# A change to a kernel

A Trainium2 kernel in raw Bass. Each change is traced through the code before it is run; then its result is given, and at the end why.

## The inputs

From the reference program:

~~~python
kernel_name = 'mk_seq_preln_d2_jaxref_r8_327f8a'
~~~

The reference program's inputs, by name, type and shape:

~~~text
L0_attn_h: float32 [4, 1024, 128]
L0_attn_W0: float32 [128, 384]
L0_attn_W1: float32 [128, 384]
L0_ffn_router_w: float32 [128, 8]
L0_ffn_router_b: float32 [8]
L0_ffn_W1: float32 [8, 128, 512]
L0_ffn_b1: float32 [8, 512]
L0_ffn_W2: float32 [8, 512, 128]
L0_ffn_b2: float32 [8, 128]
L1_attn_rms1_w: float32 [128]
L1_attn_rms2_w: float32 [128]
L1_attn_in_proj_w: float32 [512, 128]
L1_attn_conv_w: float32 [256, 4]
L1_attn_conv_b: float32 [256]
L1_attn_x_proj_w: float32 [40, 256]
L1_attn_dt_proj_w: float32 [256, 8]
L1_attn_dt_proj_b: float32 [256]
L1_attn_A_log: float32 [256, 16]
L1_attn_D_skip: float32 [256]
L1_attn_out_proj_w: float32 [128, 256]
L1_attn_fc1_w: float32 [256, 128]
L1_attn_fc1_b: float32 [256]
L1_attn_fc2_w: float32 [256, 256]
L1_attn_fc2_b: float32 [256]
L1_attn_fc3_w: float32 [128, 256]
L1_attn_fc3_b: float32 [128]
L1_ffn_wqkv: float32 [2, 128, 1536]
L1_ffn_q_scale: float32 [2, 64]
L1_ffn_k_scale: float32 [2, 64]
L1_ffn_wo: float32 [2, 512, 128]
L1_ffn_ln_g: float32 [2, 128]
L1_ffn_ln_b: float32 [2, 128]
L1_ffn_w1: float32 [2, 128, 682]
L1_ffn_b1: float32 [2, 682]
L1_ffn_w2: float32 [2, 341, 128]
L1_ffn_b2: float32 [2, 128]
~~~

## The kernel

This version passes the check below. Parts that the changes do not touch are left out, as marked.

~~~python
from collections import namedtuple
from contextlib import ExitStack
import numpy as np
import concourse.bass as bass
from concourse import mybir
F32 = mybir.dt.float32
BF16 = mybir.dt.bfloat16
U32 = mybir.dt.uint32
ACT = mybir.ActivationFunctionType
ALU = mybir.AluOpType
AX_X = mybir.AxisListType.X
P = 128
SEQS = 4
T = 1024
CH = 512
CHUNKS = T // CH
ALL = SEQS * T
EPS_LN = 1e-5
EPS_RMS = 1e-6
PRIME = 2
def done(t):
    return t + 1 + PRIME
# ... lines 23 to 36 left out
def semaphores(ctx, nc, stage, names):
    made = [nc.alloc_semaphore(f"{stage}_{n}") for n in names.split()]
# ... lines 39 to 51 left out
def layer_norm(nc, mem, name, source, into, shifted=False, rms_into=None, loads=(), arriving=None):
    centre, mean = mem["centre"], mem["mean"]
    AHEAD = 4
# ... lines 55 to 58 left out
    with ExitStack() as ctx:
        def sb(what, shape):
            return ctx.enter_context(nc.sbuf_tensor(f"{name}_{what}", shape, F32))
        kinds = 1 if rms_into is None else 2
        square = sb("square", [P, AHEAD, CH])
        log = sb("log", [P, AHEAD, kinds, CH])
        rstd = sb("rstd", [P, AHEAD, kinds, CH])
        hs = sb("shifted", [P, SEQS, 1 + T]) if shifted else None
        bank = [ctx.enter_context(nc.psum_tensor(f"{name}_bank{n}", [P, CH], F32)) for n in range(8)]
        loaded, moved, centred, squared, variance, logged, rooted, through = semaphores(
# ... lines 69 to 156 left out
def return_and_norm(ctx, nc, mem, name, bank, source, into, rms_into):
    centre, mean, ident = mem["centre"], mem["mean"], mem["ident"]
    returned = mem["returned"]
    RING = 4
    CHUNKS_IN = ALL // CH
    square = mem["u"][:, 0, 0:ALL // 2].rearrange("p (n c) -> p n c", n=RING)
    log = mem["u"][:, 1].rearrange("p (n k c) -> p n k c", n=RING, k=2)
    rstd = mem["z"][:, 0].rearrange("p (n k c) -> p n k c", n=RING, k=2)
    back, added, centred, squared, variance, logged, rooted, through = semaphores(
# ... lines 166 to 227 left out
def min_gru(ctx, nc, mem, dram):
    x = mem["x"]
    LAYERS = ((0, 0), (1, 2))
    def sb(name, shape, dt=F32):
        return ctx.enter_context(nc.sbuf_tensor(f"gru_{name}", shape, dt))
# ... lines 233 to 237 left out
    cand, update, keep, gate, value, scan, mix = (
        of.rearrange("p (l k c) -> p l k c", l=2, k=2) for of in (
            mem["u"][:, 0, 0:ALL // 2], mem["u"][:, 0, ALL // 2:], mem["u"][:, 1, 0:ALL // 2], mem["u"][:, 1, ALL // 2:],
            mem["z"][:, 1, 0:ALL // 2], mem["z"][:, 1, ALL // 2:], mem["dt"][:, 1, ALL // 2:]))
# ... lines 242 to 355 left out
E = 8
PARTS = 4
TOKEN_TILES = ALL // P
PER = CH // P
GROUP = 4
PAIR = 2
# ... lines 362 to 364 left out
SMALL = 10
# ... lines 366 to 368 left out
REGION = ALL + P
SPARE_BLOCKS = BLOCKS - TOKEN_TILES
def gru_and_experts(nc, mem, dram):
    with ExitStack() as ctx:
        def sb(name, shape):
            return ctx.enter_context(nc.sbuf_tensor(f"moe_{name}", shape, F32))
# ... lines 375 to 378 left out
             "edge": sb("edge", [P, E, TOKEN_TILES])}
        loads = [(w["router"][:], dram["router_w"]), (w["router_b"][:], dram["router_b"].partition_broadcast(P)),
# ... lines 381 to 392 left out
def experts(ctx, nc, mem, dram, w, loads, gru):
    x, mean, ident, centre = mem["x"], mem["mean"], mem["ident"], mem["centre"]
    LAST_CHUNK = 2 * SEQS - 1
    def sb(name, shape, dt=F32):
        return ctx.enter_context(nc.sbuf_tensor(f"moe_{name}", shape, dt))
    w1, w2, b1, b2, router, router_b, order, before, ones, index, numbers, edge = (w[name] for name in (
        "w1", "w2", "b1", "b2", "router", "router_b", "order", "before", "ones", "index", "numbers", "edge"))
    square, centred = (mem["dt"][:, 0, n * PAIR * CH:(n + 1) * PAIR * CH].rearrange("p (k c) -> p k c", k=PAIR)
                       for n in range(2))
    power = sb("power", [P, PAIR * PER])
# ... lines 403 to 452 left out
    small, later = semaphores(ctx, nc, "moe", "small later")
# ... lines 454 to 615 left out
    def _(act):
        for name in "columns act".split():
            act.sem_inc(s[name], PRIME)
        def squared(p, k):
            t = FRONTS[p][k]
            act.wait_ge(s["centred"], t + 1)
# ... lines 622 to 625 left out
            nc.scalar.activation(centred[:, t % 2], of[:], ACT.Copy).then_inc(s["squared"], 1)
        def varied(p):
# ... lines 628 to 632 left out
            nc.scalar.activation(power[:, 0:tiles(p)], of_variance(p), ACT.Ln, bias=EPS_LN).then_inc(s["varied"], 1)
# ... lines 634 to 681 left out
        for b in range(0, PAIRS):
# ... lines 683 to 685 left out
            for m in range(2 * GROUP):
                i = b * 2 * GROUP + m
                act.wait_ge(s["up"], done(i))
                act.wait_ge(s["down"], freed(i))
                for c in range(PARTS):
                    last = nc.scalar.activation(hidden[:, m % 2, c], bank[2 + m % 2][:, c * P:(c + 1) * P],
# ... lines 692 to 697 stand in the diff
        def scatter(p, k, first, last):
            t = FRONTS[p][k]
            pool.wait_ge(s["cleared_tile"], 1)
            pool.wait_ge(s["rows"], t + 1)
# ... lines 702 to 734 left out
    def _(dve):
# ... lines 736 to 741 left out
        def ready():
            dve.wait_ge(small, 16 * SMALL)
# ... lines 744 to 748 left out
        def choose(p):
# ... lines 750 to 755 left out
            nc.vector.tensor_tensor(logits, of_logits(p), rstd[:, p % 2, 0:n].unsqueeze(2).broadcast_to([P, n, E]),
                                    ALU.mult).then_inc(s["scaled"], 1)
            dve.wait_ge(s["scaled"], p + 1)
            nc.vector.tensor_tensor(logits, logits, router_b[:].unsqueeze(1).broadcast_to([P, n, E]),
                                    ALU.add).then_inc(s["biased"], 1)
# ... lines 761 to 766 left out
            nc.vector.tensor_tensor(logits, logits, order[:].unsqueeze(1).broadcast_to([P, n, E]),
                                    ALU.mult).then_inc(s["preferred"], 1)
# ... lines 769 to 810 left out
        nc.vector.tensor_tensor(further[:], filled_regions.unsqueeze(2)
                                .broadcast_to([1, E, TOKEN_TILES]), edge[0:1], ALU.is_gt).then_inc(s["fills"], 1)
        dve.wait_ge(s["fills"], 1)
        nc.vector.tensor_reduce(blocks[:], further[:], AX_X, ALU.add).then_inc(s["blocks"], 1)
# ... lines 815 to 824 left out
        nc.vector.tensor_reduce(expert_no[:], passed[:], AX_X, ALU.add).then_inc(s["expert_no"], 1)
        dve.wait_ge(s["expert_no"], 2)
        dve.wait_ge(s["shift"], 1)
        nc.vector.tensor_tensor(passed[:], passed[:], blocks[:].unsqueeze(1).broadcast_to([1, BLOCKS, E]),
                                ALU.mult).then_inc(s["shifted"], 1)
        nc.vector.tensor_scalar(expert_no[:], expert_no[:], float(E - 1), None, ALU.min
                                ).then_inc(s["clipped"], 1)
        dve.wait_ge(s["shifted"], 1)
        nc.vector.tensor_reduce(skipped[:], passed[:], AX_X, ALU.add).then_inc(s["shifted"], 1)
        dve.wait_ge(s["clipped"], 1)
        nc.vector.tensor_copy(block_expert[:], expert_no[:]).then_inc(s["block_expert"], 1)
        dve.wait_ge(s["shifted"], 2)
        nc.vector.tensor_tensor(block_start[:], skipped[:], slots_before[0:1], ALU.add).then_inc(s["start"], 1)
        dve.wait_ge(s["block_expert"], 1)
        dve.wait_ge(later, 16 * (len(loads) - SMALL))
# ... lines 840 to 858 left out
        def result(b, g):
            dve.wait_ge(s["emptied"], freed(b * 2 + g))
            dve.wait_ge(s["down"], done(b * 2 * GROUP + g * GROUP + GROUP - 1))
            nc.vector.tensor_tensor(out_rows[:, g], bank[4 + g][:].rearrange("p (j d) -> p j d", j=GROUP),
                                    b2_now[:, g * GROUP:(g + 1) * GROUP], ALU.add).then_inc(s["out"], 1)
# ... lines 864 to 875 left out
        dve.wait_ge(s["emptied"], freed(2 * PAIRS - 1))
        for of, first in ((5, 0), (4, GROUP // 2)):
            dve.wait_ge(s["down"], done(BLOCKS - GROUP + first + GROUP // 2 - 1))
            blocks_of = slice(first, first + GROUP // 2)
# ... lines 880 to 887 stand in the diff
        "centred spread_squared variance spread_logged rooted ready operands")
STATES = 16
CHUNK_STEPS = STATES
ALL_STEPS = 2 * SEQS * STATES
# ... lines 892 to 896 left out
AHEAD, BEHIND = 2, 4
def up_to(n, each=1):
    return (n + 1) * each
# ... lines 900 to 905 left out
MAMBA = (("dbc_w", "dbc_w", [P, 2, P], F32), ("out_w", "out_w", [P, 2, P], F32),
         ("rms_w", "rms1", [P, 1], F32), ("conv_w", "conv_w", [P, 2, 4], F32), ("conv_b", "conv_b", [P, 2], F32),
         ("skip", "skip", [P, 2], F32), ("a_log", "a_log", [P, 2, STATES], F32), ("dt_w", "dt_w", [P, 2 * P], F32),
         ("unit", "unit", [P, 1], F32))
def mamba_weights(ctx, nc):
    return {name: ctx.enter_context(nc.sbuf_tensor(f"ssm_{name}", shape, dt)) for name, _, shape, dt in MAMBA}
# ... lines 912 to 914 left out
def home(ctx, nc):
    return {name: ctx.enter_context(nc.sbuf_tensor(f"home_{name}", [P, 2, ALL], F32)) for name in ("dt", "u", "z")}
def mamba_and_attention(nc, mem, dram):
    ident, branch = mem["ident"], mem["branch"]
    x, mean, centre = mem["x"], mem["mean"], mem["centre"]
    RING = 4
    B_RING = 3
    C0, DA0, Y0, W0, W1 = 1, 2, 4, 6, 7
    with ExitStack() as ctx:
        ring = ExitStack()
        def kept(name, shape):
            return ctx.enter_context(nc.sbuf_tensor(f"ssm_{name}", shape, F32))
        def sb(name, shape, dt=F32):
            return ring.enter_context(nc.sbuf_tensor(f"ssm_{name}", shape, dt))
        dt, u, z = mem["dt"], mem["u"], mem["z"]
        x0 = dt[:, 0]
        in_w = dt[:, 1, 0:4 * P]
        dbc_w, out_w, rms_w, conv_w, conv_b, skip, a_log, dt_w, unit = (mem[name] for name, _, _, _ in MAMBA)
# ... lines 933 to 938 left out
        decay = sb("decay", [P, 2, STATES])
# ... lines 940 to 949 left out
        raw = [shared[:, :, k * 2 * CH:k * 2 * CH + 3 + CH] for k in range(CHUNKS)]
# ... lines 951 to 957 left out
        s = dict(zip(SSM.split(), semaphores(ctx, nc, "ssm", SSM)))
        r = dict(zip(SCAN.split(), semaphores(ctx, nc, "scan", SCAN)))
# ... lines 960 to 968 left out
        def real(i):
            return 0 <= i < ALL_STEPS
        def attended(i):
# ... lines 972 to 976 left out
        def _(sp):
            def load_b(i):
                t, n = divmod(i, STATES)
                if real(i - B_RING):
                    sp.wait_ge(r["dbu"], up_to(i - B_RING))
                    sp.wait_ge(b_loaded[i % B_RING], 16 * (i // B_RING))
                if n == 0:
                    sp.wait_ge(b_stored[t % 2], 16 * (2 + t // 2))
                sp.dma_start(b_all[:, i % B_RING], b_rows[n:n + 1, t * CH:(t + 1) * CH].partition_broadcast(P)
                             ).then_inc(b_loaded[i % B_RING], 16)
            for to, name in ((pick, "pick"), (fc1, "fc1"), (fc2, "fc2"), (rms2, "rms2"), (mlp_b, "mlp_b")):
                sp.dma_start(to[:], dram[name]).then_inc(r["weights"], 16)
            for t in range(2 * SEQS):
                sp.wait_ge(s["low"], done(t))
                sp.dma_start(b_rows[:, t * CH:(t + 1) * CH], low[0:2 * STATES, t % 2]).then_inc(b_stored[t % 2], 16)
# ... lines 992 to 1007 stand in the diff
                    a = apart_through(i - 2) - 1
                    if a >= 2:
                        sp.wait_ge(r["seen_apart"], a - 1)
# ... lines 1011 to 1015 left out
                if FROM <= i < FROM + len(loads):
                    to, of = loads[i - FROM]
                    sp.dma_start(to, of).then_inc(r["operands"], 16)
            for to, of in loads[ALL_STEPS + 2 - FROM:]:
# ... lines 1020 to 1023 left out
            for m, n in enumerate(b_loaded):
                sp.wait_ge(n, 16 * len(range(m, ALL_STEPS, B_RING)))
            for n in c_loaded:
                sp.wait_ge(n, 16 * (apart_through(ALL_STEPS - 1) // 2))
# ... lines 1028 to 1044 stand in the diff
                    t = b * 2 + k
                    pe.wait_ge(s["u"], done(t))
                    pe.wait_ge(s["rest1"], freed(t))
                    for half in range(2):
                        last = nc.tensor.matmul(bank[k][:], dbc_w[:, half], u[:, half, cols(t)],
                                                start=half == 0, stop=half == 1)
                    last.then_inc(s["dbc"], 1)
                for k in range(2):
# ... lines 1053 to 1060 left out
                    last.then_inc(s["dtraw"], 1)
# ... lines 1062 to 1064 left out
            for i in range(LAST_STEP + 1):
# ... lines 1066 to 1098 left out
                if t is not None:
# ... lines 1100 to 1102 left out
                    nc.tensor.matmul(bank[W1][:], mean[:], chunk_of(dt[:, 0], t), start=True, stop=True
                                     ).then_inc(r["power"], 1)
                t = posted(i, 5)
                if t is not None:
# ... lines 1107 to 1109 left out
                    pe.wait_ge(r["logged"], up_to(t))
# ... lines 1111 to 1133 left out
                if t is not None:
                    pe.wait_ge(r["x"], up_to(t))
                    nc.tensor.matmul(bank[W1][:], centre[:], chunk_of(x, t), start=True, stop=True
                                     ).then_inc(r["centred"], 1)
                t = posted(i, 15)
                if t is not None:
                    pe.wait_ge(r["spread_squared"], up_to(t))
                    nc.tensor.matmul(bank[W0][:], mean[:], chunk_of(dt[:, 0], t), start=True, stop=True
                                     ).then_inc(r["variance"], 1)
                if i == OPENS + BEHIND:
                    attend.tensor_start()
                if attended(i - BEHIND) is not None:
                    attend.tensor_step(attended(i - BEHIND))
            for g in range(attended_through(LAST_STEP - BEHIND), LAST + 1):
                attend.tensor_step(g)
        @block.scalar
        def _(act):
            for name in "raw tap z u low hi size small dtlog".split():
# ... lines 1152 to 1160 stand in the diff
                    t = b * 2 + k
                    act.wait_ge(s["dbc"], done(t))
                    act.wait_ge(s["dtraw"], freed(t))
                    act.wait_ge(b_stored[k], b * 16 + 16)
                    nc.scalar.activation(low[:, k], bank[k][:], ACT.Identity, bias=unit[:]).then_inc(s["low"], 1)
                    nc.scalar.activation(parts[:, cols(t)], bank[k][:], ACT.Copy).then_inc(s["hi"], 1)
# ... lines 1167 to 1173 stand in the diff
                        nc.scalar.activation(raw[1][:, :, 0:3], raw[0][:, :, CH:CH + 3], ACT.Copy)
                    for half in range(2):
                        last = nc.scalar.activation(raw[k][:, half, 3:3 + CH], bank[4 * k + half][:], ACT.Copy)
                    last.then_inc(s["raw"], 1)
                    act.wait_ge(s["u"], freed(t))
                    for half in range(2):
# ... lines 1180 to 1185 stand in the diff
                else:
                    reduced(0)
                if live(1):
                    act.wait_ge(s["conv"], done(t - 1))
                    act.wait_ge(s["zeroed"], 1)
# ... lines 1191 to 1194 left out
            act.preload_act_table_set("natural_log_exp_and_others")
            for b in range(0, SEQS):
                if b >= 1:
                    reduced(b)
                for k in range(2):
                    t = b * 2 + k
                    act.wait_ge(s["dtraw"], done(t))
# ... lines 1202 to 1204 left out
                    nc.scalar.activation(size[:, k], size[:, k], ACT.Exp, scale=-1.0).then_inc(s["small"], 1)
                    act.wait_ge(s["small"], done(t))
                    nc.scalar.activation(size[:, k], size[:, k], ACT.Ln, bias=1.0).then_inc(s["dtlog"], 1)
            act.wait_ge(s["decay_ready"], 1)
            act.wait_ge(s["dt"], done(2 * SEQS - 1))
            act.wait_ge(s["dtraw"], done(2 * SEQS - 1))
            def log_and_root(t, of, to, logged, rooted):
                at = chunk_of(dt[:, 1], t)
                nc.scalar.activation(at, bank[of][:], ACT.Ln, bias=EPS_RMS if of == W1 else EPS_LN
                                     ).then_inc(logged, 1)
                act.wait_ge(logged, up_to(t))
                nc.scalar.activation(at if to is None else to, at, ACT.Exp, scale=-0.5).then_inc(rooted, 1)
            for i in range(LAST_STEP + 1):
                if real(i - 2):
                    t, n = divmod(i - 2, STATES)
                    for half in range(2):
                        if real(i - 3):
                            act.wait_ge(r[f"state{half}"], up_to(i - 3))
                        nc.scalar.activation(bank[DA0 + half][:], chunk_of(dt[:, half], t), ACT.Exp,
                                             scale=decay[:, half, n:n + 1]).then_inc(r[f"da{half}"], 1)
# ... lines 1225 to 1236 left out
                if t is not None:
                    act.wait_ge(r["power"], up_to(t))
# ... lines 1239 to 1257 left out
                if t is not None:
                    act.wait_ge(r["centred"], up_to(t))
# ... lines 1260 to 1262 left out
                if t is not None:
                    act.wait_ge(r["variance"], up_to(t))
# ... lines 1265 to 1270 left out
        def _(pool):
            def increments(t):
# ... lines 1273 to 1275 left out
                nc.gpsimd.tensor_tensor(dtu[:, t % 2], dt[:, :, t * CH:(t + 1) * CH], u[:, :, t * CH:(t + 1) * CH],
                                        ALU.mult).then_inc(r["dtu"], 1)
            increments(0)
            pool.wait_ge(s["conv"], done(2 * SEQS - 1))
            for i in range(LAST_STEP + 1):
                if real(i):
# ... lines 1282 to 1286 left out
                    pool.wait_ge(b_loaded[i % B_RING], 16 * (i // B_RING + 1))
                    if real(i - RING):
                        pool.wait_ge(r["state1"], up_to(i - RING))
                    nc.gpsimd.tensor_tensor(dbu[:, i % RING], dtu[:, t % 2],
                                            b_all[:, i % B_RING:i % B_RING + 1, :].broadcast_to([P, 2, CH]), ALU.mult
                                            ).then_inc(r["dbu"], 1)
                j = i - 2
                if real(j) and j % STATES in APART:
# ... lines 1295 to 1301 left out
                    nc.gpsimd.tensor_tensor(seen[:, j % 2], state[:, j % RING],
                                            c_all[:, a % 2:a % 2 + 1].broadcast_to([P, 2, CH]), ALU.mult
                                            ).then_inc(r["seen_apart"], 1)
                if attended(i - AHEAD) is not None:
                    attend.gpsimd_step(attended(i - AHEAD))
            for g in range(attended_through(LAST_STEP - AHEAD), LAST + 1):
                attend.gpsimd_step(g)
        @block.vector
        def _(dve):
            for name in "conv0 conv1 conv rest1 mid rest2 parts dt".split():
                dve.sem_inc(s[name], PRIME)
# ... lines 1313 to 1321 stand in the diff
                    dve.wait_ge(s["tap"], done(t))
                    for tap, finished in ((2, "conv0"), (1, "conv1"), (0, "conv")):
                        for half in range(2):
                            at = raw[k][:, half, tap:tap + CH]
                            last = nc.vector.scalar_tensor_tensor(conv[:, k, half], at,
                                                                  conv_w[:, half, tap:tap + 1],
                                                                  conv[:, k, half], ALU.mult, ALU.add)
                        last.then_inc(s[finished], 1)
                        if tap:
                            dve.wait_ge(s[finished], done(t))
            dve.wait_ge(r["weights"], 80)
            nc.vector.tensor_scalar(fc1[:], fc1[:], rms2[:, 0:1], None, ALU.mult).then_inc(r["fc1_folded"], 1)
            for b in range(0, SEQS):
                for k in range(2):
# ... lines 1336 to 1340 left out
                    nc.vector.tensor_scalar(parts[64:128, cols(t)], rest[64:128, k], 1.0, None, ALU.mult).then_inc(s["mid"], 1)
# ... lines 1342 to 1345 left out
                    nc.vector.tensor_scalar(parts[96:128, cols(t)], rest[96:128, k], 1.0, None, ALU.mult).then_inc(s["parts"], 1)
# ... lines 1347 to 1353 left out
            for i in range(LAST_STEP + 1):
# ... lines 1355 to 1389 left out
                if real(j) and j % STATES not in APART:
# ... lines 1391 to 1394 left out
                    nc.vector.tensor_tensor(seen[:, j % 2], state[:, j % RING],
                                            bank[C0][:].unsqueeze(1).broadcast_to([P, 2, CH]),
                                            ALU.mult).then_inc(r["seen"], 1)
# ... lines 1398 to 1403 left out
HEADS = 8
# ... lines 1405 to 1412 left out
LAYERS = 2
PER_LAYER = SEQS * TILES
ALL_TILES = LAYERS * PER_LAYER
PER_CHUNK = CH // TILE
LAYER_CHUNKS = ALL // CH
ALL_CHUNKS = LAYERS * LAYER_CHUNKS
# ... lines 1419 to 1423 left out
def attend_operands(ctx, nc, mem):
    def sb(name, shape, dt=F32):
        return ctx.enter_context(nc.sbuf_tensor(f"ffn_{name}", shape, dt))
# ... lines 1427 to 1452 left out
def attend_loads(mem, dram, layer):
    loads = [(mem["wqkv"][layer], dram["wqkv"][layer]),
# ... lines 1455 to 1461 left out
    for c, (first, size) in enumerate(HID_PARTS):
        loads.append((mem["w2"][0:size, layer, c], dram["w2"][layer, first:first + size]))
    for n, name in enumerate(("q_scale", "k_scale")):
        row = dram[name][layer:layer + 1]
        loads.append((mem["scales"][:, layer, 0, n], row.partition_broadcast(P)))
# ... lines 1467 to 1473 stand in the diff
OPERANDS = 16 * LAYERS * (8 + PARTS_OF_HID + 6)
Attention = namedtuple("Attention", "sync_program tensor_start tensor_step scalar_step gpsimd_step "
                                    "vector_start vector_step")
def attention(ctx, nc, mem, dram, r):
    x, branch, ident, centre, mean = (mem[name] for name in ("x", "branch", "ident", "centre", "mean"))
    def sb(name, shape, dt=F32):
        return ctx.enter_context(nc.sbuf_tensor(f"at_{name}", shape, dt))
    wqkv, wo, turn, scales, w1, w2, ln_g, ln_b, b1, b2 = (mem[name] for name in (
        "wqkv", "wo", "turn", "scales", "w1", "w2", "ln_g", "ln_b", "b1", "b2"))
    qk, square, prob, qT, pT, oT, hidden, normed = (mem[name] for name in (
        "qk", "square", "prob", "qT", "pT", "oT", "hidden", "normed"))
# ... lines 1485 to 1487 left out
    hs2 = sb("hs2", [P, 2, 1 + T])
    direct = sb("direct", [P, TURNED, 2 * INNER])
    crossed = square
    sums = sb("sums", [P, 2, 2 * HEADS])
    floor = sb("floor", [P, 2, 2 * HEADS])
    log = sb("log", [P, 2, 2 * HEADS])
    rnorm = sb("rnorm", [P, 2, 2 * HEADS])
# ... lines 1495 to 1500 left out
    power = sb("power", [P, CH])
    ln = sb("ln", [P, CH])
    rstd = sb("rstd", [P, CH])
    two = ctx.enter_context(nc.psum_tensor("at_two", [P, 2, CH], F32))
    scores = ctx.enter_context(nc.psum_tensor("at_scores", [P, 2, CH], F32))
    one = ctx.enter_context(nc.psum_tensor("at_one", [P, CH], F32))
    glu = [ctx.enter_context(nc.psum_tensor(f"glu_bank{n}", [P, CH], F32)) for n in range(3)]
    GATE_BANK, VALUE_BANK, WO_BANK, VARIANCE_BANK, DOWN_BANK = (1, 2, 0), (2, 0, 2), 1, 2, 0
# ... lines 1509 to 1514 stand in the diff
        return n % TILES == 0
    def chunk_at(g, step):
        c, phase = divmod(g - FIRST - step, PER_CHUNK)
        return c if phase == 0 and 0 <= c < ALL_CHUNKS else None
    def sequence(buffer, c):
        return buffer[:, c // CHUNKS % 2, c % CHUNKS * CH:(c % CHUNKS + 1) * CH]
    def mixes(n):
        return 16 * sum(2 for m in range(n % 2, n + 1, 2) if not opens(m))
    def sync_program():
        def shift(q):
            if q < SEQS:
                sp.wait_ge(r["ready"], up_to(q * CHUNKS + CHUNKS - 1))
            for c in range(q * CHUNKS, (q + 1) * CHUNKS):
                k = c % CHUNKS
# ... lines 1529 to 1534 left out
        sp.wait_ge(s["edge"], 2)
        shift(0)
        for g in range(LAST + 1):
            if real(g) and g % TILES == 3 and g + TILES < ALL_TILES:
                q = g // TILES + 1
                sp.wait_ge(s["hs"], 4 * 16 * q)
                if q >= 2:
                    sp.wait_ge(s["qk_proj"], up_to((q - 1) * TILES - 1))
                if q >= SEQS:
# ... lines 1544 to 1550 stand in the diff
                    sp.wait_ge(s["centred"], up_to((q - 1) * CHUNKS - 1))
                of = chunk_of(branch, c)
                sp.wait_ge(s["hs2"], 32 * c)
                sp.dma_start(hs2[0:64, q % 2, k * CH:(k + 1) * CH], of[0:64]).then_inc(s["hs2"], 16)
                sp.dma_start(hs2[64:128, q % 2, 1 + k * CH:1 + (k + 1) * CH], of[64:128]).then_inc(s["hs2"], 16)
            if real(g) and not opens(g):
                sp.wait_ge(s["v_copied"], up_to(g))
# ... lines 1558 to 1563 left out
            c = chunk_at(g, 7)
# ... lines 1565 to 1570 left out
    def tensor_start():
        pe.wait_ge(r["operands"], OPERANDS)
        for layer in range(LAYERS):
            for m in range(2):
                for p, (first, size) in enumerate(HID_PARTS):
                    at = (layer * 2 + m) * PARTS_OF_HID + p
                    last = nc.tensor.matmul(glu[0][0:size, at:at + 1],
                                            w1[:, layer, m * HID + first:m * HID + first + size],
                                            ln_b[:, layer:layer + 1], start=True, stop=True)
        last.then_inc(s["lb_done"], 1)
    def to_rows(c):
# ... lines 1582 to 1584 left out
        else:
            pe.wait_ge(r["ready"], up_to(2 * SEQS - 1))
        for m in range(4):
            last = nc.tensor.matmul(glu[WO_BANK][:], wo[c // LAYER_CHUNKS][:, m], oT[:, m // 2, m % 2],
# ... lines 1589 to 1603 stand in the diff
        return nc.tensor.matmul(glu[to][0:size, :],
                                w1[:, c // LAYER_CHUNKS, m * HID + first:m * HID + first + size],
                                normed, start=True, stop=True)
    def gates(c):
        pe.wait_ge(s["normed"], up_to(c))
        pe.wait_ge(s["logged"], up_to(c))
        if c == 0:
            pe.wait_ge(s["folded"], 1)
# ... lines 1612 to 1622 left out
    def down(c, parts):
        for p in parts:
            size = HID_PARTS[p][1]
            pe.wait_ge(s["prod"], c * PARTS_OF_HID + max(p, 1) + 1)
            last = nc.tensor.matmul(glu[DOWN_BANK][:], w2[0:size, c // LAYER_CHUNKS, p], hidden[p][0:size],
# ... lines 1628 to 1630 left out
    def tensor_step(g):
        n = g - SCORE
        if real(n):
# ... lines 1634 to 1636 left out
            if real(g - 1):
                pe.wait_ge(s["qk_copied"], up_to(g - 1))
            for half, name in enumerate(("qT", "kT")):
# ... lines 1640 to 1643 left out
                last.then_inc(s[name], 1)
        if chunk_at(g, 4) is not None:
            gates(chunk_at(g, 4))
        if chunk_at(g, 5) is not None:
# ... lines 1648 to 1655 stand in the diff
            at = hs[:, g // TILES % 2, g % TILES * TILE:(g % TILES + 1) * TILE]
            if real(n):
                pe.wait_ge(s["kT_copied"], up_to(n))
            elif real(g - 1):
                pe.wait_ge(s["qk_copied"], up_to(g - 1))
# ... lines 1661 to 1664 left out
            last.then_inc(s["qk_proj"], 1)
            if real(g - OUT):
                pe.wait_ge(s["oT_copied"], up_to(g - OUT))
            elif real(g - 1):
                pe.wait_ge(s["v_copied"], up_to(g - 1))
            nc.tensor.matmul(one[:], at, wqkv[g // PER_LAYER][:, 2 * INNER:], start=True, stop=True
                             ).then_inc(s["v_proj"], 1)
        if chunk_at(g, 0) is not None:
            to_rows(chunk_at(g, 0))
        if chunk_at(g, 1) is not None:
            centring(chunk_at(g, 1))
        if chunk_at(g, 6) is not None:
            down(chunk_at(g, 6), (0, 1))
        if chunk_at(g, 7) is not None:
            down(chunk_at(g, 7), (2,))
        m = g - VALUE
        if real(m):
            pe.wait_ge(s["weighted"], up_to(m))
            if real(g):
                pe.wait_ge(s["qk_copied"], up_to(g))
# ... lines 1685 to 1692 left out
        if real(n):
            pe.wait_ge(s["kT_copied"], up_to(n))
            if real(n - 1):
                pe.wait_ge(s["shifted"], up_to(n - 1))
# ... lines 1697 to 1703 left out
            else:
                pe.wait_ge(s["masked"], n)
# ... lines 1706 to 1730 left out
        if real(n):
            pe.wait_ge(s["pT_copied"], up_to(n))
            if real(g):
                pe.wait_ge(s["v_copied"], up_to(g))
            elif real(n - 1):
# ... lines 1736 to 1750 left out
                            last = nc.tensor.matmul(one[to, at:at + WINDOW],
                                                    values_of[:, n % HELD, h * HEAD:(h + 1) * HEAD],
                                                    pT[:, pair + 4 * odd, q * WINDOW:(q + 1) * WINDOW],
                                                    start=True, stop=True)
# ... lines 1755 to 1761 stand in the diff
        nc.scalar.activation(rstd[:], ln[:], ACT.Exp, scale=-0.5).then_inc(s["rooted"], 1)
    def gelus(c):
        if c >= 1:
            act.wait_ge(s["down"], up_to(c - 1))
        for p, (first, size) in enumerate(HID_PARTS):
            act.wait_ge(s["gates"], c * PARTS_OF_HID + p + 1)
            nc.scalar.activation(hidden[p][0:size], glu[GATE_BANK[p]][0:size, :], ACT.Gelu,
                                 bias=b1[0:size, c // LAYER_CHUNKS, 1, p:p + 1]).then_inc(s["gelu"], 1)
    def squares(g):
        act.wait_ge(s["qk_copied"], up_to(g))
        if real(g - 2):
            act.wait_ge(s["added"], up_to(g - 2))
        nc.scalar.activation(square[g % 2], qk[g % 2], ACT.Square).then_inc(s["square"], 1)
    def scalar_step(g):
# ... lines 1776 to 1800 left out
        if real(n):
            act.wait_ge(s["shifted"], up_to(n))
            nc.scalar.activation(prob[n % 2], prob[n % 2], ACT.Exp).then_inc(s["prob"], 1)
        n = g - SCORE
        if real(n) and n >= 1:
            if n == 1:
                act.wait_ge(s["masks"], 32)
            act.wait_ge(s["shifted"], up_to(n - 1))
            opening = int(opens(n))
            nc.scalar.activation(scores[:].rearrange("p a (h j) -> p (a h) j", h=4),
                                 mask[:, opening:opening + 1].broadcast_to([P, HEADS, TILE]), ACT.Copy
                                 ).then_inc(s["masked"], 1)
        n = g - NORM
        if real(n):
            act.wait_ge(s["floor"], up_to(n))
            nc.scalar.activation(log[:, n % 2], floor[:, n % 2], ACT.Ln, scale=2.0 ** 30
                                 ).then_inc(s["log"], 1)
            act.wait_ge(s["log"], up_to(n))
            if real(n - 2):
                act.wait_ge(s["scaled"], up_to(n - 2))
            nc.scalar.activation(rnorm[:, n % 2], log[:, n % 2], ACT.Exp, scale=-0.5,
                                 bias=float(15 * np.log(2.0))).then_inc(s["rnorm"], 1)
# ... lines 1823 to 1825 left out
        if real(g):
            act.wait_ge(s["qk_proj"], up_to(g))
            if g == 0:
                act.wait_ge(r["ready"], up_to(2 * SEQS - 3))
            if real(g - 2):
                act.wait_ge(s["crossed"], up_to(g - 2))
# ... lines 1832 to 1888 left out
    def tables(layer):
# ... lines 1890 to 1893 left out
    def fold():
        dve.wait_ge(s["lb_done"], 1)
# ... lines 1896 to 1903 left out
        last.then_inc(s["folded"], 1)
    def prods(c, parts):
        for p in parts:
# ... lines 1907 to 1909 left out
            nc.vector.scalar_tensor_tensor(hidden[p][0:size], glu[VALUE_BANK[p]][0:size, :],
                                           b1[0:size, c // LAYER_CHUNKS, 0, p:p + 1], hidden[p][0:size],
                                           ALU.add, ALU.mult).then_inc(s["prod"], 1)
    def leave(c):
# ... lines 1914 to 1917 left out
        else:
            dve.wait_ge(s["hs2"], up_to(c, 32))
        nc.vector.scalar_tensor_tensor(to, glu[DOWN_BANK][:], b2[:, c // LAYER_CHUNKS:c // LAYER_CHUNKS + 1], to,
                                       ALU.add, ALU.add).then_inc(s["branch"], 1)
    def vector_step(g):
        n = g - NORM
        if real(n):
            dve.wait_ge(s["square"], up_to(n))
            nc.vector.tensor_reduce(sums[:, n % 2], square[n % 2].rearrange("p (h d) -> p h d", d=HEAD),
                                    AX_X, ALU.add).then_inc(s["sums"], 1)
            dve.wait_ge(s["sums"], up_to(n))
            if real(n - 2):
                dve.wait_ge(s["log"], up_to(n - 2))
            nc.vector.tensor_scalar(floor[:, n % 2], sums[:, n % 2], 1e-24, None, ALU.max
                                    ).then_inc(s["floor"], 1)
            if real(n - TURNED):
                dve.wait_ge(s["kT"], up_to(n - TURNED))
            if n % PER_LAYER == 0:
                dve.wait_ge(s["tables"], 2 * (n // PER_LAYER + 1))
            table = turn[n // PER_LAYER]
            for m in range(2):
                of = qk[n % 2][:, m * INNER:(m + 1) * INNER].rearrange("p (h d) -> p h d", d=HEAD)
                to = direct[:, n % TURNED, m * INNER:(m + 1) * INNER].rearrange("p (h d) -> p h d", d=HEAD)
                nc.vector.tensor_tensor(
                    to, of, table[:, 0, n % TILES, m:m + 1].broadcast_to([P, HEADS, HEAD]), ALU.mult)
            for half in range(2):
                h0, h1 = 32 * half, 32 * (1 - half)
                for m in range(2):
                    of = qk[n % 2][:, m * INNER:(m + 1) * INNER].rearrange("p (h d) -> p h d", d=HEAD)
                    to = crossed[n % 2][:, m * INNER:(m + 1) * INNER].rearrange("p (h d) -> p h d", d=HEAD)
                    last = nc.vector.tensor_tensor(
                        to[:, :, h0:h0 + 32], of[:, :, h1:h1 + 32],
                        table[:, 1, n % TILES, m:m + 1, h0:h0 + 32].broadcast_to([P, HEADS, 32]), ALU.mult)
            last.then_inc(s["crossed"], 1)
        n = g - EXP
        if real(n):
            dve.wait_ge(s["prob"], up_to(n))
            nc.vector.tensor_reduce(total[:, n % 2], prob[n % 2], AX_X, ALU.add).then_inc(s["total"], 1)
# ... lines 1956 to 1959 left out
        if g == 0:
            tables(1)
            fold()
        c = chunk_at(g, 0)
        if c is not None:
# ... lines 1965 to 1970 stand in the diff
        if chunk_at(g, 6) is not None:
            prods(chunk_at(g, 6), (2,))
        c = chunk_at(g, 3)
        if c is not None:
# ... lines 1975 to 1977 left out
            nc.vector.tensor_tensor(normed, glu[WO_BANK][:], rstd[:], ALU.mult).then_inc(s["normed"], 1)
        if chunk_at(g, 7) is not None:
            leave(chunk_at(g, 7))
        n = g - SCORE
        if real(n):
            dve.wait_ge(s["sim"], up_to(n))
            of = scores[:].rearrange("p a (h j) -> p (a h) j", h=4)
# ... lines 1985 to 1990 left out
            nc.vector.tensor_tensor(prob[n % 2], of,
                                    peak[:, n % 2].unsqueeze(2).broadcast_to([P, HEADS, TILE]),
                                    ALU.subtract).then_inc(s["shifted"], 1)
# ... lines 1994 to 1998 left out
        mem = {name: ctx.enter_context(nc.sbuf_tensor(name, shape, F32)) for name, shape in (
            ("x", [P, ALL]), ("branch", [P, ALL]), ("centre", [P, P]), ("mean", [P, P]), ("ident", [P, P]))}
# ... lines 2001 to 2010 left out
def shape_constants():
    eye = np.eye(P, dtype=np.float32)
    mean = np.full((P, P), 1.0 / P, np.float32)
# ... lines 2014 to 2019 left out
    masked = np.where(own, key > query, query > key)
# ... lines 2021 to 2037 left out
    edge = (np.arange(E)[:, None] * REGION + np.arange(TOKEN_TILES)[None, :] * P).astype(np.float32)
    return {"numbers": numbers, "before": np.triu(np.ones((P, P), np.float32), 1), "index": index, "edge": edge.reshape(1, -1), "ones": np.ones((P, P), np.float32), "order": order, "eye16": eye.astype(bf16), "mask": mask.astype(bf16), "turn": turn, "ident": eye, "unit": (np.arange(P) == 40).astype(np.float32)[:, None], "mean": mean, "centre": eye - mean, "pick": pick.astype(mybir.dt.np(BF16))}
def laid_out(i):
# ... lines 2041 to 2043 left out
    dbc = np.zeros((2 * P, P), x_proj.dtype)
# ... lines 2045 to 2088 left out
def kernel(**inputs):
# ... lines 2090 to 2095 left out
    dram = {k[3:]: nc.dram_tensor(k, v.shape, mybir.dt.from_np(v.dtype), kind="ExternalInput").ap()
# ... lines 2097 to 2101 left out
~~~

## The check

Each version is built for the chip and then run in the instruction-level simulator with its race detector on. The run must end, and the outputs must be finite and agree with the reference within bounds. A version can fail by a data race, a semaphore race, a deadlock, NaN or inf, wrong values, a read of memory that it has not written, or a refusal by the build. The simulator fills memory that was never written with NaN and refuses most reads of bytes that still belong to an earlier tile. The race detector takes semaphore waits and drains, with what follows from them, as order. Queue order serves between TensorE's matmuls and transposes, except in the row-tile case below; on another engine it does not order a compute instruction's write after an earlier compute instruction's read, whatever the distance. It also counts as data races, when nothing orders them, two engines on one PSUM bank and 32-partition quadrant, reads included; two matmuls from different row tiles of one tiling mode into one bank and quadrant; and two Pool instructions in which different Q7 cores both read or both write the same 16 partitions, the cores being counted from each operand's start partition. A wait on an engine's compute instruction covers its earlier compute instructions. Most reads of SBUF or PSUM bytes last written under another tensor's name are refused, padding included.

## Change 1, to the kernel above

~~~diff
--- before.py
+++ after.py
@@ -692,6 +692,9 @@
                                                 ACT.Gelu, bias=b1_now[:, m % 4, c:c + 1])
                 last.then_inc(s["act"], 1)
         returning.scalar_program()
+        act.wait_ge(later, 16 * (len(loads) - SMALL))
+        nc.scalar.activation(mem["a_log"][:], mem["a_log"][:], ACT.Exp)
+        act.preload_act_table_set("silu_and_others")
     @block.gpsimd
     def _(pool):
         pool.sem_inc(s["emptied"], PRIME)
@@ -880,8 +883,10 @@
             nc.vector.tensor_tensor(out_rows[:, 1, blocks_of],
                                     bank[of][:].rearrange("p (j d) -> p j d", j=GROUP)[:, blocks_of],
                                     b2_now[:, GROUP:][:, blocks_of], ALU.add).then_inc(s["out"], 1)
+        in_w = mem["dt"][:, 1, 0:4 * P]
+        nc.vector.tensor_scalar(in_w, in_w, mem["rms_w"][:, 0:1], None, ALU.mult)
         returning.vector_program()
-SSM = ("folded zeroed decay decay_ready uz raw tap z conv0 conv1 "
+SSM = ("zeroed decay_ready u_in uz raw tap z conv0 conv1 "
        "conv u dbc low hi rest1 mid rest2 parts dtraw size small dtlog dt")
 SCAN = ("dtu c da0 da1 dbu state0 state1 carried seen seen_apart y gated out branch "
         "weights fc3 fc1_folded squared power logged rstd normed up hidden0 half hidden1 down x "
@@ -992,16 +997,18 @@
                 if t == 0:
                     for n in range(B_RING):
                         load_b(n)
+                if t == 2:
+                    load_b(B_RING)
             sp.wait_ge(s["dbc"], done(2 * SEQS - 1))
             sp.dma_start(fc3[:], dram["fc3"]).then_inc(r["fc3"], 16)
             loads = attend_loads(mem, dram, 0) + attend_loads(mem, dram, 1)
             FROM = POST + (SEQS - 1) * STATES + 24
             for i in range(ALL_STEPS + 2):
-                if i == B_RING:
+                if i == B_RING + 1:
                     sp.wait_ge(s["dtraw"], done(2 * SEQS - 1))
                     for m in b_stored:
                         sp.wait_ge(m, 16 * (1 + SEQS))
-                if real(i) and i >= B_RING:
+                if real(i) and i > B_RING:
                     load_b(i)
                 if real(i - 2) and (i - 2) % STATES in APART:
                     t, n = divmod(i - 2, STATES)
@@ -1028,17 +1035,17 @@
             attend.sync_program()
         @block.tensor
         def _(pe):
-            for name in "uz dbc dtraw".split():
+            for name in "u_in uz dbc dtraw".split():
                 pe.sem_inc(s[name], PRIME)
-            pe.wait_ge(s["folded"], 1)
             for b in range(0, SEQS):
                 for k in range(2):
                     t = b * 2 + k
                     pe.wait_ge(s["z"], freed(t))
-                    for m in range(4):
+                    for m, made in enumerate((None, "u_in", None, "uz")):
                         last = nc.tensor.matmul(bank[4 * k + m][:], in_w[:, m * P:(m + 1) * P], x0[:, cols(t)],
                                                 start=True, stop=True)
-                    last.then_inc(s["uz"], 1)
+                        if made:
+                            last.then_inc(s[made], 1)
             pe.wait_ge(s["z"], done(2 * SEQS - 2))
             for b in range(0, SEQS):
                 for k in range(2):
@@ -1152,9 +1159,6 @@
                 act.sem_inc(s[name], PRIME)
             for n in b_stored:
                 act.sem_inc(n, 16)
-            act.preload_act_table_set("natural_log_exp_and_others")
-            nc.scalar.activation(decay[:], a_log[:], ACT.Exp).then_inc(s["decay"], 1)
-            act.preload_act_table_set("silu_and_others")
             act.wait_ge(s["zeroed"], 1)
             def reduced(b):
                 for k in range(2):
@@ -1167,7 +1171,7 @@
             def step(b, k, live):
                 t = b * 2 + k
                 if live(0):
-                    act.wait_ge(s["uz"], done(t))
+                    act.wait_ge(s["u_in"], done(t))
                     act.wait_ge(s["conv"], freed(t))
                     act.wait_ge(s["raw"], freed(t + 1))
                     if k == 1:
@@ -1180,6 +1184,7 @@
                         last = nc.scalar.activation(conv[:, k, half], bank[4 * k + half][:], ACT.Identity,
                                                     scale=conv_w[:, half, 3:4], bias=conv_b[:, half:half + 1])
                     last.then_inc(s["tap"], 1)
+                    act.wait_ge(s["uz"], done(t))
                     for half in range(2):
                         last = nc.scalar.activation(z[:, half, cols(t)], bank[4 * k + 2 + half][:], ACT.Silu)
                     last.then_inc(s["z"], 1)
@@ -1313,9 +1318,7 @@
             nc.vector.memset(raw[0][:, :, 0:3], 0.0).then_inc(s["zeroed"], 1)
             for half in range(2):
                 nc.vector.tensor_scalar(skip_w[:, half], ident[:], skip[:, half:half + 1], None, ALU.mult)
-            nc.vector.tensor_scalar(in_w, in_w, rms_w[:, 0:1], None, ALU.mult).then_inc(s["folded"], 1)
-            dve.wait_ge(s["decay"], 1)
-            nc.vector.tensor_scalar(decay[:], decay[:], -1.0, None, ALU.mult).then_inc(s["decay_ready"], 1)
+            nc.vector.tensor_scalar(decay[:], a_log[:], -1.0, None, ALU.mult).then_inc(s["decay_ready"], 1)
             for b in range(0, SEQS):
                 for k in range(2):
                     t = b * 2 + k
@@ -1467,7 +1470,7 @@
         for to, of in ((0, 32), (32, 0)):
             loads.append((mem["scales"][:, layer, 1, n, to:to + 32], row[:, of:of + 32].partition_broadcast(P)))
     return loads
-FFN = ("masked zeroed edge tables lb_done folded v_proj qk_proj v_copied qk_copied square sums floor log rnorm crossed "
+FFN = ("mixed_last masked zeroed edge tables lb_done folded v_proj qk_proj v_copied qk_copied square sums floor log rnorm crossed "
        "added scaled qT kT qT_copied kT_copied sim peak shifted prob total inv weighted pT pT_copied av oT_copied "
        "wo attended centred squared variance logged rooted normed gates gelu values prod down branch summed "
        "masks hs hs2 mixed0 mixed1 stored")
@@ -1509,6 +1512,7 @@
     s = dict(zip(FFN.split(), semaphores(ctx, nc, "ffn", FFN)))
     mixed = (s["mixed0"], s["mixed1"])
     sp, pe, act, pool, dve = nc.sync, nc.tensor, nc.scalar, nc.gpsimd, nc.vector
+    LAST_CHUNK_OF_ALL = ALL_CHUNKS - 1
     def real(n):
         return 0 <= n < ALL_TILES
     def opens(n):
@@ -1544,7 +1548,7 @@
                     sp.wait_ge(s["branch"], up_to((q - SEQS) * CHUNKS + CHUNKS - 1))
                 shift(q)
             c = chunk_at(g, 0)
-            if c is not None:
+            if c is not None and c != LAST_CHUNK_OF_ALL:
                 sp.wait_ge(s["attended"], up_to(c))
                 k, q = c % CHUNKS, c // CHUNKS
                 if q >= 2:
@@ -1589,15 +1593,24 @@
                                     start=m == 0, stop=m == 3)
         last.then_inc(s["wo"], 1)
     def centring(c):
-        pe.wait_ge(s["hs2"], up_to(c, 32))
-        pe.wait_ge(s["attended"], up_to(c))
+        if c == LAST_CHUNK_OF_ALL:
+            pe.wait_ge(s["hs2"], up_to(c - 1, 32))
+            pe.wait_ge(s["mixed_last"], 1)
+            pe.wait_ge(s["attended"], up_to(c))
+        else:
+            pe.wait_ge(s["hs2"], up_to(c, 32))
+            pe.wait_ge(s["attended"], up_to(c))
         nc.tensor.matmul(glu[WO_BANK][:], centre[:], sequence(hs2, c), start=True, stop=True
                          ).then_inc(s["centred"], 1)
+    def variance_bank(c):
+        return scores[:, 1] if c == LAST_CHUNK_OF_ALL else glu[VARIANCE_BANK][:]
     def variance(c):
         pe.wait_ge(s["squared"], up_to(c))
-        if c >= 1:
+        if c == LAST_CHUNK_OF_ALL:
+            pe.wait_ge(s["shifted"], up_to(ALL_TILES - 1))
+        elif c >= 1:
             pe.wait_ge(s["prod"], up_to(c - 1, PARTS_OF_HID))
-        nc.tensor.matmul(glu[VARIANCE_BANK][:], mean[:], power[:], start=True, stop=True
+        nc.tensor.matmul(variance_bank(c), mean[:], power[:], start=True, stop=True
                          ).then_inc(s["variance"], 1)
     def up(c, m, p, to):
         first, size = HID_PARTS[p]
@@ -1648,8 +1661,11 @@
             values(chunk_at(g, 5), (0, 1))
         if chunk_at(g, 6) is not None:
             values(chunk_at(g, 6), (2,))
-        if chunk_at(g, 3) is not None:
-            variance(chunk_at(g, 3))
+        c = chunk_at(g, 3)
+        if c is not None and c != LAST_CHUNK_OF_ALL:
+            variance(c)
+        if chunk_at(g, 2) == LAST_CHUNK_OF_ALL:
+            variance(LAST_CHUNK_OF_ALL)
         if real(g):
             if opens(g):
                 pe.wait_ge(s["hs"], 64 * (g // TILES + 1))
@@ -1755,7 +1771,7 @@
             last.then_inc(s["av"], 1)
     def root(c):
         act.wait_ge(s["variance"], up_to(c))
-        nc.scalar.activation(ln[:], glu[VARIANCE_BANK][:], ACT.Ln, bias=EPS_LN).then_inc(s["logged"], 1)
+        nc.scalar.activation(ln[:], variance_bank(c), ACT.Ln, bias=EPS_LN).then_inc(s["logged"], 1)
         act.wait_ge(s["logged"], up_to(c))
         if c >= 1:
             act.wait_ge(s["normed"], up_to(c - 1))
@@ -1965,6 +1981,13 @@
             at = chunk_of(branch, c)
             dve.wait_ge(s["wo"], up_to(c))
             dve.wait_ge(s["hs"], 64 * (c // CHUNKS + 1))
+            if c == LAST_CHUNK_OF_ALL:
+                k, q = c % CHUNKS, c // CHUNKS
+                dve.wait_ge(s["centred"], up_to((q - 1) * CHUNKS - 1))
+                nc.vector.tensor_tensor(hs2[0:64, q % 2, k * CH:(k + 1) * CH], at[0:64], glu[WO_BANK][0:64, :], ALU.add)
+                nc.vector.tensor_tensor(hs2[64:128, q % 2, 1 + k * CH:1 + (k + 1) * CH], at[64:128],
+                                        glu[WO_BANK][64:128, :], ALU.add).then_inc(s["mixed_last"], 1)
+                dve.wait_ge(s["mixed_last"], 1)
             nc.vector.tensor_tensor(at, at, glu[WO_BANK][:], ALU.add).then_inc(s["attended"], 1)
         if chunk_at(g, 5) is not None:
             prods(chunk_at(g, 5), (0, 1))
~~~

### Trace

1. Hunks in order.
   - Experts, scalar: wait on `later`, in-place Exp of `a_log`, preload silu.
   - Experts, vector: `in_w` (`mem["dt"][:, 1, 0:512]`) is scaled by `rms_w` before `returning.vector_program()`.
   - SSM names: `folded` and `decay` out, `u_in` in.
   - SP: `load_b(3)` moves to after the store of t=2; the bulk wait moves to i=4.
   - PE: `folded` wait removed, `u_in` incremented after m=1, `uz` after m=3.
   - ACT: Exp and both preloads removed; raw copies wait on `u_in`, Silu on `uz`.
   - DVE: `decay = -a_log`, no fold.
   - FFN: `mixed_last` added. Chunk 15 gets its shifted copy from DVE, not SP DMA; its variance goes to `scores[:, 1]`, one step earlier.

2. `a_log` and `in_w` in the experts stage: who writes them first? The old mamba program read `a_log`, `in_w` and `rms_w` on ACT and DVE with no printed DMA wait before the reads, so the loads belong to an earlier stage. DVE has passed `small` and `dve.wait_ge(later, 16 * (len(loads) - SMALL))`; ACT takes the latter now. The load list itself is left out. Both names alias the same tensors (`home_dt`, `ssm_a_log`), so no foreign-name read arises.

3. Does anything else in that stage touch `dt[:, 1, 0:512]`? Printed users: `square, centred` in `dt[:, 0, 0:2048]`, the GRU's `mix` in `dt[:, 1, 2048:]`, and the return's rings in `u` and `z[:, 0]`. None overlaps. The old data also had to be intact at mamba's start.

4. Crossing into mamba: PE reads `in_w` without `folded`, and DVE reads `a_log` without `decay`. The programs sit in separate blocks, and the stage boundary likely orders engines. Other things hidden under `folded`: PE's first matmul still waits on `s["z"]` at `freed(0)`; `skip_w` is read only in the scan, after many DVE semaphores. `decay_ready` is still incremented once and ACT waits for 1.

5. `u_in`: PRIME 2 on PE, then +1 per t. ACT waits `done(t)` = t+3. Trip t=0: m=0,1 write banks 0 and 1, `u_in` reaches 3; ACT reads `bank[0]`, `bank[1]` while PE writes 2 and 3, which are other banks. `uz` reaches 3 after m=3, before Silu reads banks 2, 3. t=1 uses 4..7. t=7: 10 and 10. Reuse: PE waits `z` at `freed(t)`; Silu comes after the raw copies and the tap in ACT's order, so `z` covers all four banks.

6. `load_b(3)` at t=2: `real(0)` gives a wait on `dbu` ≥ 1 and `b_loaded[0]` ≥ 16. Can SP stall for ever while stores t=3..7 remain? `dbu(0)` needs `b_loaded[0]` = 16 (issued at t=0), `conv` done(7) (a phase without SP), and `dtu(0)`, hence `dt` for t=0. ACT reaches dtlog for b=0 after `reduced(0)`, needing only the primed `b_stored`. If dt(0) lagged to b=1, `reduced(1)` needs `b_stored` ≥ 32 in both, given by the stores t=0,1, already issued. `size[:, k]` has two slots, so dt(0) cannot lag far. The waits in the body of `increments` are left out, but it is called ahead of Pool's `conv` wait for t=0. No cycle shows.

7. Side effect: `dbu(3)` may now run before the last `dtraw`, into slot 3. Does slot 3 hide something of the dt phase? Slots 0..2 could already be written at that time in the passing code, and Pool waits for all of `conv`. `raw` lies at stride 1024 in `shared`; its aliases are on left-out lines. `b_all[:, 0]` was also loaded early before, and its reuse waits for `dbu(0)`. A c load at i=3 would lose the `dtraw` wait if 1 is in APART; APART is not printed. This remains a residual risk.

8. Chunk 15 on DVE: k=1, q=7. The wait is `centred` ≥ up_to(11) = 12, so chunks 10 and 11, last users of slot 1, are centred and their DMAs seen. Writes: partitions 0–63 columns 512..1023, partitions 64–127 columns 513..1024; the row has 1025. Chunk 14's DMA covers 0..511 and 1..512, disjoint. Operands are one SBUF and one PSUM tensor, start partitions 0 and 64, legal. The in-place add follows `dve.wait_ge(s["mixed_last"], 1)`, whose increment covers both earlier reads. WO_BANK is reused only after `attended` 16.

9. `centring(15)`: `hs2` ≥ up_to(14, 32) = 480, plus `mixed_last`; column 512 of the upper half comes from chunk 14, covered by that 480. The total of `hs2` is now 480. Does anybody still wait for 512? `leave` has `dve.wait_ge(s["hs2"], up_to(c, 32))` in an else branch whose condition is left out. That wait protects SP's read of `branch`. FFN has `summed`, which would suit a second-layer branch, where c=15 falls; the printed lines do not settle it. SP's own `32 * c` peaks at 448.

10. Variance 15: PE at step 2 waits `squared` 16 and `shifted` 64. Is that reachable? Centring 15 ran at step 1; chunk 14 is then at step 6, and all tiles have finished by shape (`chunk_at(g,0)=15` already needs tile 63's output). Squaring needs `centred` and the freed `power`, not `down(14)`, which PE issues afterwards. So no cycle.

11. Bank `scores[:, 1]`: the last DVE read is `shifted` 64, ACT's mask copies precede the last sim, and nothing later touches it. `scores` is 2 KiB per row of dim 1, one bank; start=True. ACT reads it after `variance` 16 under the same name.

12. The dropped `prod(14)` wait also guarded bank 2 for `gates(15)`. Gates waits `normed` 16; DVE issues `prods(14, (2,))` a step before `normed(15)`, so that wait covers it. Gelu and branch waits are untouched.

13. Semaphores: two out and one in, then one in; the total is unchanged. Values are equal: `-exp(a_log)`, the same fold, the same sum.

14. Weighing: no fault follows from printed lines. The riskiest new access is the DVE write of chunk 15 into `hs2`, closed by the `centred` ≥ 12 wait and `mixed_last`. The remaining doubt is the unseen condition in `leave`, which could hang at `hs2` 512. A pass is forecast.

Verdict before the run: it passes the check (chance of passing: 78 in 100).

### Result

The version passed the check.

## Why change 1 passed

A near version failed with a data race:

~~~text
RaceCondition: Single-core race (core 0)
WRITE(branch) without proper synchronization with prior op READ(branch) which is DVE instruction #1746, but this WRITE is only synchronized with DVE instructions through #1745.
Prior Instruction I-18621 : DVE TensorTensor wait:S[ffn_centred]>=12 out=[dt.float32@at_hs2_set+1537:[[2050, 64], [1, 512]]] in=[dt.float32@branch_set+3584:[[4096, 64], [1, 512]], dt.float32@glu_bank1_set:[[512, 64], [1, 512]]] op=AluOpType.add 
[cut]
~~~

From that version to this one:

~~~diff
--- before.py
+++ after.py
@@ -1988,4 +1988,5 @@
                 nc.vector.tensor_tensor(hs2[64:128, q % 2, 1 + k * CH:1 + (k + 1) * CH], at[64:128],
                                         glu[WO_BANK][64:128, :], ALU.add).then_inc(s["mixed_last"], 1)
+                dve.wait_ge(s["mixed_last"], 1)
             nc.vector.tensor_tensor(at, at, glu[WO_BANK][:], ALU.add).then_inc(s["attended"], 1)
         if chunk_at(g, 5) is not None:
~~~

The place most open to breaking is the special case for chunk 15 on the Vector engine. Two `tensor_tensor` instructions read halves of `at`, the `branch` chunk, into `hs2`, and the next instruction writes the whole of `at` in place. The line that keeps it right is `dve.wait_ge(s["mixed_last"], 1)` before `nc.vector.tensor_tensor(at, at, glu[WO_BANK][:], ALU.add)`.

The near version differs only by that line. Its message names the first read, DVE instruction #1746: output offset 1537 = 1025 + 512 is slot 1, second half, and branch offset 3584 = 7 × 512 is that chunk. The write was ordered only through #1745. The upper-half read very likely lacked order too, though the message does not name it.

The deciding rules are the check's: queue order on this engine does not order a write after an earlier read, and a wait on an engine's compute instruction covers its earlier compute instructions. `mixed_last` is incremented by the second read, so one wait covers both.

The writes into `hs2` are held by the wait on `centred` ≥ 12, which the message prints. Variance 15 in `scores[:, 1]` is held by `shifted` at `up_to(ALL_TILES - 1)`. The simulator pass leaves the chip's own behaviour without that wait open; that was not run there.

The trace in hindsight. The forecast was right. Step 8 decided it: it paired the in-place add with the wait on `mixed_last` and said that the increment covers both reads, which the near version's race confirms. Recounted: `up_to(11)` is 12, `up_to(14, 32)` is 480, and SP's `32 * c` peaks at 14 × 32 = 448.

Steps 2, 4, 6, 7, 9, 10 and 11 rested partly on left-out lines: the load list, the stage boundary, `freed`, `increments`, APART and the aliases, the condition in `leave`, the tile size, and other uses of `scores`. The pass settles that no wait for 512 on `hs2` hung the run, and that the earlier `load_b(B_RING)` and the later `dtraw` wait raised no race or deadlock.

To carry over. When a DMA copy is replaced by engine instructions that read a buffer which the next instruction on that engine overwrites in place, check for a semaphore wait on the last read before the write, since under this check queue order alone does not serve on the Vector engine.
